# A change to a kernel

A Trainium2 kernel in Tile for eight cores. Each change is traced through the code before it is run; then its result is given, and at the end why.

## The inputs

From the reference program:

~~~python
kernel_name = 'mk_vit_tower_d1_tok_img1024_r4_f1b3a9'
~~~

The reference program's inputs, by name, type and shape, before any split over the cores:

~~~text
x: bfloat16 [32, 3, 96, 96]
L0_tok_W: bfloat16 [256, 768]
L0_tok_b: bfloat16 [256]
L0_tok_class_token: bfloat16 [1, 1, 256]
L0_tok_pos_embedding: bfloat16 [1, 37, 256]
L0_attn_ln1_w: bfloat16 [256]
L0_attn_ln1_b: bfloat16 [256]
L0_attn_q_w: bfloat16 [256, 256]
L0_attn_q_b: bfloat16 [256]
L0_attn_k_w: bfloat16 [256, 256]
L0_attn_k_b: bfloat16 [256]
L0_attn_v_w: bfloat16 [256, 256]
L0_attn_v_b: bfloat16 [256]
L0_attn_o_w: bfloat16 [256, 256]
L0_attn_o_b: bfloat16 [256]
L0_attn_ln2_w: bfloat16 [256]
L0_attn_ln2_b: bfloat16 [256]
L0_attn_fc_w: bfloat16 [1024, 256]
L0_attn_fc_b: bfloat16 [1024]
L0_attn_proj_w: bfloat16 [256, 1024]
L0_attn_proj_b: bfloat16 [256]
L0_ffn_gate_w: bfloat16 [16, 256]
L0_ffn_Wg: bfloat16 [16, 1024, 256]
L0_ffn_Wu: bfloat16 [16, 1024, 256]
L0_ffn_Wd: bfloat16 [16, 256, 1024]
L0_ffn_Sg: bfloat16 [512, 256]
L0_ffn_Su: bfloat16 [512, 256]
L0_ffn_Sd: bfloat16 [256, 512]
~~~

## The kernel

This version passes the check below.

~~~python
from concourse import mybir
import concourse.bass as bass
BF = mybir.dt.bfloat16
F32 = mybir.dt.float32
I32 = mybir.dt.int32
ALU = mybir.AluOpType
AF = mybir.ActivationFunctionType
ET = mybir.EngineType
AX = mybir.AxisListType.X
EPS = 1e-5
ALL = [list(range(8))]
LNEXP = "natural_log_exp_and_others"
GELU = "gelu_and_others"
def input_shard_spec():
    r = ("core_a", "core_b", "hbm")
    return {
        "x": (r, None, None, None),
        "L0_ffn_Wg": (r, None, None),
        "L0_ffn_Wu": (r, None, None),
        "L0_ffn_Wd": (r, None, None),
    }
def kernel(tc, ins, outs):
    nc = tc.nc
    with tc.sbuf_pool(name="sb", bufs=1) as sb, tc.psum_pool(name="ps", bufs=1) as ps:
        with tc.manual_schedule(engines={ET.PE, ET.Activation, ET.DVE}):
            body(tc, nc, sb, ps, ins, outs)
def body(tc, nc, sb, ps, ins, outs):
    V, A, G, T = nc.vector, nc.scalar, nc.gpsimd, nc.tensor
    def ap(n):
        h = ins[n]
        return h[tuple(slice(None) for _ in h.shape)]
    def t(shape, dt, name):
        return sb.tile(shape, dt, name=name)
    cnt = [0]
    cur = []
    def open_m(name, bufs):
        cm = tc.psum_pool(name=name, bufs=1)
        cur[:] = [cm, cm.__enter__(), bufs]
    def close_m():
        cur[0].__exit__(None, None, None)
    def pm(name):
        cnt[0] += 1
        return cur[1].tile([128, 512], F32, name=f"{name}{cnt[0]}", tag="m", bufs=cur[2])
    open_m("ma", 5)
    def ptw():
        cnt[0] += 1
        return ps.tile([128, 1024], BF, name=f"tw{cnt[0]}", tag="tw", bufs=1)
    def pw():
        cnt[0] += 1
        return ps.tile([128, 1024], BF, name=f"w{cnt[0]}", tag="w", bufs=2)
    def mm(out, lhsT, rhs, start, stop):
        return T.matmul(out, lhsT=lhsT, rhs=rhs, start=start, stop=stop, skip_group_check=True)
    def act(out, in_, func, **kw):
        return A.activation(out=out, in_=in_, func=func, **kw)
    A.preload_act_table_set(LNEXP)
    wz = t([128, 512], BF, "wz")
    V.memset(wz[:], 0.0)
    def warm(n, tag="tw"):
        cnt[0] += 1
        d = ps.tile([128, 512], F32, name=f"warm{cnt[0]}", tag=tag, bufs=1 if tag == "tw" else 2)
        for _ in range(n):
            mm(d[:], wz[:, 0:128], wz[:], True, True)
    def keep(z, n):
        for _ in range(n):
            mm(z[:], wz[:, 0:128], wz[:], False, False)
    idt = t([128, 128], BF, "idt")
    G.memset(idt[:], 0.0)
    G.affine_select(out=idt[:], in_=idt[:], pattern=[[-1, 128]], compare_op=ALU.not_equal, fill=1.0, base=0, channel_multiplier=1)
    Pm = t([39, 148], BF, "Pm")
    G.memset(Pm[:], 0.0)
    G.affine_select(out=Pm[:, 0:144], in_=Pm[:, 0:144], pattern=[[0, 4], [-1, 36]], compare_op=ALU.not_equal, fill=1.0, base=-1, channel_multiplier=1)
    G.affine_select(out=Pm[:, 0:144], in_=Pm[:, 0:144], pattern=[[0, 144]], compare_op=ALU.not_equal, fill=1.0, base=-37, channel_multiplier=1)
    G.affine_select(out=Pm[:, 144:148], in_=Pm[:, 144:148], pattern=[[0, 4]], compare_op=ALU.not_equal, fill=1.0, base=0, channel_multiplier=1)
    G.affine_select(out=Pm[:, 144:148], in_=Pm[:, 144:148], pattern=[[0, 4]], compare_op=ALU.not_equal, fill=1.0, base=-38, channel_multiplier=1)
    ones1 = t([1, 160], BF, "ones1")
    V.memset(ones1[:], 1.0)
    epst = t([128, 2], F32, "epst")
    V.memset(epst[:, 0:1], EPS)
    V.memset(epst[:, 1:2], EPS * EPS)
    def nat(name):
        return sb.tile([128, 4096], BF, name=name, tag=name[:3], bufs=1)
    xr = t([72, 16, 96], BF, "xr")
    nc.sync.dma_start(out=xr[:].rearrange("k p w -> k (p w)"), in_=ap("x").rearrange("b c (g p) w -> (b c g) (p w)", g=6))
    Wn = t([128, 2, 768], BF, "Wn")
    nc.sync.dma_start(out=Wn[:], in_=ap("L0_tok_W").rearrange("(h d) k -> d h k", h=2))
    ld = lambda out, in_: nc.sync.dma_start(out=out, in_=in_)
    posb = t([39, 256], BF, "posb")
    ld(posb[0:37, :], ap("L0_tok_pos_embedding")[0])
    ld(posb[37:38, :], ap("L0_tok_b").unsqueeze(0))
    ld(posb[38:39, :], ap("L0_tok_class_token")[0])
    qkvn = t([128, 3, 2, 256], BF, "qkvn")
    bqkv = t([1, 768], BF, "bqkv")
    for i, n in enumerate("qkv"):
        ld(qkvn[:, i], ap(f"L0_attn_{n}_w").rearrange("(h d) k -> d h k", h=2))
    for i, n in enumerate("qkv"):
        ld(bqkv[0:1, i * 256:i * 256 + 256], ap(f"L0_attn_{n}_b").unsqueeze(0))
    lnv = t([8, 128], BF, "lnv")
    for i, n in enumerate(["ln1_w", "ln1_b", "ln2_w", "ln2_b"]):
        ld(lnv[2 * i:2 * i + 2, :], ap("L0_attn_" + n).rearrange("(h d) -> h d", h=2))
    on = t([128, 2, 256], BF, "on")
    ld(on[:], ap("L0_attn_o_w").rearrange("(h d) k -> d h k", h=2))
    fcn = sb.tile([128, 8, 256], BF, name="fcn", tag="fcn", bufs=1)
    ld(fcn[:], ap("L0_attn_fc_w").rearrange("(c d) k -> d c k", d=128))
    pjn = sb.tile([128, 2, 1024], BF, name="pjn", tag="pjn", bufs=1)
    ld(pjn[:], ap("L0_attn_proj_w").rearrange("(h d) k -> d h k", h=2))
    ob = t([1, 256], BF, "ob")
    ld(ob[:], ap("L0_attn_o_b").unsqueeze(0))
    fcb = t([1, 1024], BF, "fcb")
    ld(fcb[:], ap("L0_attn_fc_b").unsqueeze(0))
    pjb = t([1, 256], BF, "pjb")
    ld(pjb[:], ap("L0_attn_proj_b").unsqueeze(0))
    gan = t([16, 256], BF, "gan")
    ld(gan[:], ap("L0_ffn_gate_w"))
    Wgt, Wut = nat("Wgn"), nat("Wun")
    Wgn = Wgt[:].rearrange("p (e c k) -> p e c k", e=2, c=8)
    Wun = Wut[:].rearrange("p (e c k) -> p e c k", e=2, c=8)
    Wdn = t([128, 2, 2, 1024], BF, "Wdn")
    Sgn = t([128, 4, 256], BF, "Sgn")
    Sun = t([128, 4, 256], BF, "Sun")
    Sdn = t([128, 2, 512], BF, "Sdn")
    for e in range(2):
        nc.sync.dma_start(out=Wgn[:, e], in_=ap("L0_ffn_Wg")[e].rearrange("(c d) k -> d c k", d=128))
        nc.sync.dma_start(out=Wun[:, e], in_=ap("L0_ffn_Wu")[e].rearrange("(c d) k -> d c k", d=128))
    nc.sync.dma_start(out=Sgn[:], in_=ap("L0_ffn_Sg").rearrange("(c d) k -> d c k", d=128))
    nc.sync.dma_start(out=Sun[:], in_=ap("L0_ffn_Su").rearrange("(c d) k -> d c k", d=128))
    nc.sync.dma_start(out=Sdn[:], in_=ap("L0_ffn_Sd").rearrange("(h d) k -> d h k", h=2))
    for e in range(2):
        nc.sync.dma_start(out=Wdn[:, e], in_=ap("L0_ffn_Wd")[e].rearrange("(h d) k -> d h k", h=2))
    units = []
    def evac(i, out, in_):
        if i % 2 == 0:
            V.tensor_copy(out=out, in_=in_)
        else:
            A.copy(out=out, in_=in_)
    def queue(dst, blocks):
        for k in range(0, len(blocks), 4):
            units.append((dst, k * 128, blocks[k:k + 4]))
    def pmb():
        cnt[0] += 1
        return cur[1].tile([128, 1024], BF, name=f"mw{cnt[0]}", tag="m", bufs=cur[2])
    def bg_pe(n=2, pool=pw):
        pt = pool()
        todo = [units.pop(0) for _ in range(n)]
        for j, src in enumerate(b for u in todo for b in u[2]):
            T.transpose(pt[:, j * 128:j * 128 + 128], src, idt[:])
        return pt, todo
    def bg_ev(eng, work):
        pt, todo = work
        assert all(u[0] is todo[0][0] for u in todo)
        k, n = todo[0][1], 512 * len(todo)
        evac(eng, todo[0][0][:, k:k + n], pt[:, 0:n])
    def bg(eng, n=2):
        bg_ev(eng, bg_pe(n))
    woT = t([128, 2, 256], BF, "woT")
    fcT = t([128, 8, 2, 128], BF, "fcT")
    pjT = t([128, 8, 256], BF, "pjT")
    WgT = t([128, 2, 8, 2, 128], BF, "WgT")
    WuT = t([128, 2, 8, 2, 128], BF, "WuT")
    WdT = t([128, 2, 8, 256], BF, "WdT")
    SgT = t([128, 4, 2, 128], BF, "SgT")
    SuT = t([128, 4, 2, 128], BF, "SuT")
    SdT = t([128, 4, 256], BF, "SdT")
    queue(fcT[:].rearrange("p c k n -> p (c k n)"), [fcn[:, c, kh * 128:kh * 128 + 128] for c in range(8) for kh in range(2)])
    queue(woT[:].rearrange("p k n -> p (k n)"), [on[:, dh, kh * 128:kh * 128 + 128] for kh in range(2) for dh in range(2)])
    queue(pjT[:].rearrange("p c d -> p (c d)"), [pjn[:, dh, c * 128:c * 128 + 128] for c in range(8) for dh in range(2)])
    for e in range(2):
        for dst, src in ((WgT, Wgn), (WuT, Wun)):
            queue(dst[:, e].rearrange("p c k n -> p (c k n)"), [src[:, e, c, kh * 128:kh * 128 + 128] for c in range(8) for kh in range(2)])
    queue(SgT[:].rearrange("p c k n -> p (c k n)"), [Sgn[:, c, kh * 128:kh * 128 + 128] for c in range(4) for kh in range(2)])
    queue(SuT[:].rearrange("p c k n -> p (c k n)"), [Sun[:, c, kh * 128:kh * 128 + 128] for c in range(4) for kh in range(2)])
    queue(SdT[:].rearrange("p c d -> p (c d)"), [Sdn[:, dh, c * 128:c * 128 + 128] for c in range(4) for dh in range(2)])
    for e in range(2):
        queue(WdT[:, e].rearrange("p c d -> p (c d)"), [Wdn[:, e, dh, c * 128:c * 128 + 128] for c in range(8) for dh in range(2)])
    warm(6)
    xo = t([72, 6, 16, 16], BF, "xo")
    xrv = xr[:].rearrange("k p (g q) -> k g p q", g=6)
    V.tensor_copy(out=xo[:, :, 0:8], in_=xrv[:, :, 0:8])
    A.copy(out=xo[:, 2:6, 8:16], in_=xrv[:, 2:6, 8:16])
    V.tensor_copy(out=xo[:, 0:2, 8:16], in_=xrv[:, 0:2, 8:16])
    xs = t([128, 2, 3, 148], BF, "xs")
    WT = t([128, 6, 256], BF, "WT")
    for ph in range(2):
        pt = pw()
        for g in range(6):
            T.transpose(pt[:, g * 72:g * 72 + 72], xo[:, g, 8 * ph:8 * ph + 8].rearrange("k p q -> k (p q)"), idt[0:72, 0:72])
        for c in range(3):
            evac(ph + c, xs[:, ph, c, 0:144].rearrange("p (b h g) -> p b h g", b=4, h=6),
                 pt[:, 0:432].rearrange("p (g b c h) -> p c b h g", g=6, b=4, c=3)[:, c])
    for i in range(3):
        pt = cur[1].tile([128, 1024], BF, name=f"wt{i}", tag="m", bufs=5)
        for j in range(2):
            for h in range(2):
                T.transpose(pt[:, j * 256 + h * 128:j * 256 + h * 128 + 128], Wn[:, h, (2 * i + j) * 128:(2 * i + j) * 128 + 128], idt[:])
        evac(i, WT[:, 2 * i:2 * i + 2].rearrange("p k d -> p (k d)"), pt[:, 0:512])
    wt4 = cur[1].tile([128, 1024], BF, name="wt4", tag="m", bufs=5)
    h0p = [pm("h0")[0:74, 0:256] for _ in range(2)]
    for g in range(2):
        mm(h0p[g], Pm[:, g * 74:g * 74 + 74], posb[:], True, False)
        n = 74 if g == 0 else 70
        for k in range(6):
            mm(h0p[g][0:n], xs[:, k % 2, k // 2, g * 74:g * 74 + n], WT[:, k], False, k == 5)
    wqkv = t([128, 2, 768], BF, "wqkv")
    wtl = []
    for i in range(3):
        pt = pw() if i < 2 else wt4
        wtl.append(pt)
        for kh in range(2):
            for dh in range(2):
                T.transpose(pt[:, kh * 256 + dh * 128:kh * 256 + dh * 128 + 128], qkvn[:, i, dh, kh * 128:kh * 128 + 128], idt[:])
    zA, zB = pm("zA"), pm("zB")
    pt = ptw()
    T.transpose(pt[:, 0:8], lnv[:], idt[0:8, 0:8])
    mm(zA[:], ones1[:, 0:128], bqkv[:, 0:512], True, False)
    for j in range(4):
        mm(zB[32 * j:32 * j + 32, :], ones1[:, 128:160], bqkv[:, 256:768], True, False)
    def stats(src, name):
        st = t([74, 2, 6], F32, name + "st")
        mv = t([74, 2, 2], F32, name + "mv")
        return st, mv
    def stat(src, st, mv, g):
        V.bn_stats(out=st[:, g], in_=src[g] if isinstance(src, list) else src[:, g])
        V.bn_aggr(out=mv[:, g], in_=st[:, g])
    lt = t([74, 2], F32, "lt")
    def rstd(mv, r, g, scale=1.0, bias=0):
        act(lt[:, g:g + 1], mv[:, g, 1:2], AF.Ln, scale=scale, bias=epst[0:74, bias:bias + 1])
        return act(r[:, g:g + 1], lt[:, g:g + 1], AF.Exp, scale=-0.5)
    def add_ln(x, a, b, st, mv, r):
        for g in range(2):
            V.tensor_tensor(out=x[:, g], in0=a[:, g], in1=b[g], op=ALU.add)
        for g in range(2):
            V.bn_stats(out=st[:, g], in_=x[:, g])
        for g in range(2):
            V.bn_aggr(out=mv[:, g], in_=st[:, g])
        act(lt[:], mv[:, :, 1], AF.Ln, scale=1.0, bias=epst[0:74, 0:1])
        act(r[:], lt[:], AF.Exp, scale=-0.5)
    st1, mv1 = stats(h0p, "l1")
    r1, r1x = t([74, 2], F32, "r1"), t([74, 2], F32, "r1x")
    xn = t([74, 2, 256], BF, "xn")
    h0 = t([74, 2, 256], F32, "h0")
    x1 = t([74, 2, 256], F32, "x1")
    for g in range(2):
        stat(h0p, st1, mv1, g)
        rstd(mv1, r1, g, 1.0 + EPS, 1)
    lnT = t([128, 8], F32, "lnT")
    V.tensor_copy(out=lnT[:], in_=pt[:, 0:8])
    def wq(i, eng):
        evac(eng, wqkv[:, :, i * 256:i * 256 + 256], wtl[i][:, 0:512].rearrange("p (k d) -> p k d", k=2))
    for g in range(2):
        V.tensor_scalar(out=xn[:, g], in0=h0p[g], scalar1=mv1[:, g, 0:1], scalar2=r1[:, g:g + 1], op0=ALU.subtract, op1=ALU.mult)
    wq(2, 1)
    wq(0, 1)
    wq(1, 1)
    keep(zA, 2)
    def featmajor(src, dst, wi, vonly=False):
        pt = ptw()
        for g in range(2):
            for kh in range(2):
                T.transpose(pt[:, kh * 148 + g * 74:kh * 148 + g * 74 + 74], src[:, g, kh * 128:kh * 128 + 128], idt[0:74, 0:74])
        for kh in range(2):
            s = pt[:, kh * 148:kh * 148 + 148]
            d = dst[:, kh, 0:148]
            if wi is None:
                if kh == 0:
                    V.tensor_copy(out=dst[:, :, 0:148], in_=pt[:, 0:296].rearrange("p (k n) -> p k n", k=2))
            elif kh == 0 or vonly:
                V.tensor_scalar(out=d, in0=s, scalar1=lnT[:, wi + kh:wi + kh + 1], scalar2=lnT[:, wi + 2 + kh:wi + 3 + kh], op0=ALU.mult, op1=ALU.add)
            else:
                act(d, s, AF.Identity, scale=lnT[:, wi + 1:wi + 2], bias=lnT[:, wi + 3:wi + 4])
    xnT = t([128, 2, 160], BF, "xnT")
    G.memset(xnT[:, :, 148:160], 0.0)
    featmajor(xn, xnT, 0, True)
    zV = pm("zV")
    mm(zV[:, 0:256], ones1[:, 0:128], bqkv[:, 512:768], True, False)
    for j in range(4):
        mm(zV[32 * j:32 * j + 32, 256:320], ones1[:, 128:160], bqkv[:, 64 * j:64 * j + 64], False, False)
    bg(0)
    for kh in range(2):
        mm(zA[:], xnT[:, kh, 0:128], wqkv[:, kh, 0:512], False, kh == 1)
    for kh in range(2):
        for j in range(4):
            mm(zB[32 * j:32 * j + 32, :], xnT[:, kh, 128:160], wqkv[:, kh, 256:768], False, kh == 1)
    for kh in range(2):
        mm(zV[:, 0:256], xnT[:, kh, 0:128], wqkv[:, kh, 512:768], False, kh == 1)
    for kh in range(2):
        for j in range(4):
            mm(zV[32 * j:32 * j + 32, 256:320], xnT[:, kh, 128:160], wqkv[:, kh, 64 * j:64 * j + 64], False, kh == 1)
    def phi_exp(z, n, name):
        e = t([128, n], BF, name + "e")
        act(e[:], z, AF.Exp)
        return e
    def phi_min(e):
        V.tensor_scalar(out=e[:], in0=e[:], scalar1=1.0, scalar2=None, op0=ALU.min)
    def phi(z, e, n, name):
        r = t([128, n], BF, name)
        V.scalar_tensor_tensor(out=r[:], in0=z, scalar=1.0, in1=e[:], op0=ALU.add, op1=ALU.max)
        return r
    vA = t([128, 17, 16], BF, "vA")
    vB = t([128, 17, 16], BF, "vB")
    G.memset(vA[:, 16, :], 1.0)
    G.memset(vB[:, 16, :], 1.0)
    eA = phi_exp(zA[:], 512, "qkA")
    ekB = phi_exp(zB[:, 0:256], 256, "kB")
    eqB = phi_exp(zV[:, 256:320], 64, "qB")
    A.copy(out=vA[:, 0:16, :], in_=zV[:, 0:256].rearrange("p (h e) -> p e h", h=16))
    A.copy(out=vB[:, 0:16, :], in_=zB[:, 256:512].rearrange("p (h e) -> p e h", h=16))
    bg(1)
    for g in range(2):
        A.copy(out=h0[:, g], in_=h0p[g])
    w1 = bg_pe(1)
    w2 = bg_pe(2, ptw)
    phi_min(eA)
    phi_min(ekB)
    qkA = phi(zA[:], eA, 512, "qkA")
    phi_min(eqB)
    jobs = [(qkA[:, 64 * c:64 * c + 64], qkA[:, 256:512], vA, V) for c in range(4)]
    prs, p2s, Sbs = {}, {}, {}
    def prod1(n):
        q, k, v, E = jobs[n]
        pr = sb.tile([128, 4, 16, 16], BF, name=f"pr{n}", tag="pr", bufs=5)
        E.tensor_tensor(out=pr[:], in0=q.rearrange("p (h d) -> p h d", h=4).unsqueeze(2).to_broadcast([128, 4, 16, 16]),
                        in1=k.rearrange("p (h d) -> p h d", h=16).unsqueeze(1).to_broadcast([128, 4, 16, 16]), op=ALU.mult)
        prs[n] = pr
    def sum1(n, S):
        for d in range(16):
            mm(S, idt[:], prs[n][:].rearrange("p h g d -> p (h g) d")[:, :, d], d == 0, d == 15)
        Sb = t([128, 4, 16], BF, f"Sb{n}")
        A.copy(out=Sb[:].rearrange("p h g -> p (h g)"), in_=S)
        Sbs[n] = Sb
    def prod2(n):
        q, k, v, E = jobs[n]
        p2 = sb.tile([128, 4, 17, 16], BF, name=f"p2{n}", tag="p2", bufs=5)
        E.tensor_tensor(out=p2[:], in0=Sbs[n][:].unsqueeze(2).to_broadcast([128, 4, 17, 16]),
                        in1=v[:].unsqueeze(1).to_broadcast([128, 4, 17, 16]), op=ALU.mult)
        p2s[n] = p2
    atA = t([128, 256], BF, "atA")
    atB = t([128, 64], BF, "atB")
    NDs = []
    def sum2(n):
        ND = pm("ND")
        NDs.append(ND)
        for d in range(16):
            mm(ND[:, 0:68], idt[:], p2s[n][:].rearrange("p h e g -> p (h e) g")[:, :, d], d == 0, d == 15)
    def norm(n):
        ndv = NDs[n][:, 0:68].rearrange("p (h e) -> p h e", e=17)
        rc = t([128, 4], F32, f"rc{n}")
        V.reciprocal(out=rc[:], in_=ndv[:, :, 16])
        at = atA[:, 64 * n:64 * n + 64] if n < 4 else atB[:]
        V.tensor_tensor(out=at.rearrange("p (h e) -> p h e", e=16), in0=ndv[:, :, 0:16], in1=rc[:].unsqueeze(2).to_broadcast([128, 4, 16]), op=ALU.mult)
    prod1(0)
    kB = phi(zB[:, 0:256], ekB, 256, "kB")
    qB = phi(zV[:, 256:320], eqB, 64, "qB")
    jobs.append((qB[:], kB[:], vB, G))
    prod1(4)
    sum1(0, pm("S")[:, 0:64])
    bg_ev(1, w1)
    w3 = bg_pe()
    prod1(1)
    prod1(2)
    sum1(1, pm("S")[:, 0:64])
    bg_ev(1, w3)
    prod2(0)
    prod1(3)
    sum1(2, pm("S")[:, 0:64])
    w3 = bg_pe()
    prod2(1)
    sum1(4, pm("S")[:, 0:64])
    prod2(4)
    sum1(3, pm("S")[:, 0:64])
    for g in range(2):
        rstd(mv1, r1x, g)
    for g in range(2):
        G.tensor_scalar(out=x1[:, g], in0=h0[:, g], scalar1=mv1[:, g, 0:1], scalar2=r1x[:, g:g + 1], op0=ALU.subtract, op1=ALU.mult)
    bg_ev(1, w2)
    prod2(2)
    prod2(3)
    bg_ev(0, w3)
    sum2(0)
    w4 = bg_pe()
    norm(0)
    sum2(1)
    bg_ev(1, w4)
    norm(1)
    w5 = bg_pe()
    sum2(2)
    bg_ev(0, w5)
    norm(2)
    sum2(3)
    norm(3)
    op = [pm("op")[0:74, 0:256] for _ in range(2)]
    sum2(4)
    norm(4)
    aT = t([128, 2, 148], BF, "aT")
    pt = ptw()
    for kh in range(2):
        T.transpose(pt[:, kh * 128:kh * 128 + 128], atA[:, kh * 128:kh * 128 + 128], idt[:])
    mm(op[0], ones1[:, 0:74], ob[:], True, False)
    V.tensor_copy(out=aT[:, :, 0:128], in_=pt[:, 0:256].rearrange("p (k n) -> p k n", k=2))
    ptb = pw()
    T.transpose(ptb[0:64, 0:128], atB[:], idt[:])
    T.transpose(ptb[64:128, 0:128], atB[:], idt[:])
    mm(op[1], ones1[:, 0:74], ob[:], True, False)
    for kh in range(2):
        mm(op[0], aT[:, kh, 0:74], woT[:, kh], False, kh == 1)
    bv = ptb[:, 0:128].rearrange("p (a b n) -> p a b n", a=2, b=2)
    V.tensor_copy(out=aT[0:64, :, 128:148], in_=bv[0:64, :, 0, 0:20])
    V.tensor_copy(out=aT[64:128, :, 128:148], in_=bv[64:128, :, 1, 0:20])
    x2 = t([74, 2, 256], F32, "x2")
    st2, mv2 = stats(x2, "l2")
    r2 = t([74, 2], F32, "r2")
    xn2 = t([74, 2, 256], BF, "xn2")
    for kh in range(2):
        mm(op[1], aT[:, kh, 74:148], woT[:, kh], False, kh == 1)
    works = [bg_pe(), bg_pe()]
    warm(1)
    z = [pm("z") for _ in range(3)]
    zg_ = ((0, 3), (3, 6), (6, 8))
    gaT = t([128, 2, 16], BF, "gaT")
    pt = ptw()
    for kh in range(2):
        T.transpose(pt[:, kh * 16:kh * 16 + 16], gan[:, kh * 128:kh * 128 + 128], idt[0:16, 0:16])
    for i, (c0, c1) in enumerate(zg_):
        for c in range(c0, c1):
            mm(z[i][:, (c - c0) * 148:(c - c0) * 148 + 148], fcb[:, c * 128:c * 128 + 128], ones1[:, 0:148], c == c0, False)
    add_ln(x2, x1, op, st2, mv2, r2)
    V.tensor_copy(out=gaT[:].rearrange("p k e -> p (k e)"), in_=pt[:, 0:32])
    A.preload_act_table_set(GELU)
    bg_ev(1, works[0])
    for g in range(2):
        V.tensor_scalar(out=xn2[:, g], in0=x2[:, g], scalar1=mv2[:, g, 0:1], scalar2=r2[:, g:g + 1], op0=ALU.subtract, op1=ALU.mult)
    hx = t([74, 2, 256], F32, "hx")
    G.tensor_tensor(out=hx[:], in0=h0[:], in1=x2[:], op=ALU.add)
    warm(3)
    xn2T = t([128, 2, 148], BF, "xn2T")
    featmajor(xn2, xn2T, 4, True)
    bg_ev(0, works[1])
    gT = t([128, 8, 148], BF, "gT")
    sel = t([4, 128], BF, "sel")
    G.memset(sel[:], 0.0)
    for b in (0, -2):
        G.affine_select(out=sel[:], in_=sel[:], pattern=[[-1, 2], [0, 64]], compare_op=ALU.not_equal, fill=1.0, base=b, channel_multiplier=1)
    blk = t([128, 128], BF, "blk")
    G.memset(blk[:], 0.0)
    G.memset(blk[0:64, 0:64], 1.0)
    G.memset(blk[64:128, 64:128], 1.0)
    ji = t([128, 1], I32, "ji")
    G.iota(ji[0:64], pattern=[[0, 1]], base=0, channel_multiplier=1)
    G.iota(ji[64:128], pattern=[[0, 1]], base=0, channel_multiplier=1)
    jf = t([128, 1], F32, "jf")
    V.tensor_copy(out=jf[:], in_=ji[:])
    th0 = t([128, 1], F32, "th0")
    de = t([128, 1], F32, "de")
    ti = t([128, 1], I32, "ti")
    V.tensor_scalar(out=ti[:], in0=ji[:], scalar1=24, scalar2=1 << 23, op0=ALU.logical_shift_left, op1=ALU.bitwise_or)
    V.tensor_scalar(out=th0[:], in0=ti[:].bitcast(F32), scalar1=1.0, scalar2=None, op0=ALU.mult)
    nz = t([128, 1], F32, "nz")
    V.tensor_scalar(out=nz[:], in0=jf[:], scalar1=0.5, scalar2=None, op0=ALU.is_gt)
    V.tensor_tensor(out=th0[:], in0=th0[:], in1=nz[:], op=ALU.mult)
    n1 = t([128, 1], F32, "n1")
    V.tensor_scalar(out=n1[:], in0=jf[:], scalar1=1.5, scalar2=-0.25, op0=ALU.is_gt, op1=ALU.mult)
    V.tensor_scalar(out=n1[:], in0=n1[:], scalar1=1.0, scalar2=None, op0=ALU.add)
    V.tensor_tensor(out=de[:], in0=th0[:], in1=n1[:], op=ALU.mult)
    dB = t([128, 4, 128], BF, "dB")
    V.tensor_scalar(out=dB[:, 0], in0=blk[:], scalar1=de[:], scalar2=None, op0=ALU.mult)
    W2 = t([128, 4, 2], BF, "W2")
    for i in range(1, 4):
        V.tensor_scalar(out=dB[:, i], in0=blk[:], scalar1=3.0 / 64 ** i, scalar2=None, op0=ALU.mult)
    for i in range(4):
        V.tensor_copy(out=W2[:, i], in_=dB[:, i, 0:128:64])
    cj = t([128, 4], F32, "cj")
    base = 1.0
    cfin = 1.0 - sum(3.0 / 64 ** i for i in range(1, 4))
    for i in range(1, 4):
        V.tensor_scalar(out=cj[:, i:i + 1], in0=jf[:], scalar1=3.0 / 64 ** i, scalar2=1.0 - sum(3.0 / 64 ** q for q in range(1, i)), op0=ALU.mult, op1=ALU.add)
    id4 = idt[0:4, 0:4]
    onesb = t([128, 128], BF, "onesb")
    G.memset(onesb[:], 1.0)
    tri = t([128, 128], BF, "tri")
    G.memset(tri[:], 1.0)
    G.affine_select(out=tri[:], in_=tri[:], pattern=[[1, 128]], compare_op=ALU.is_ge, fill=0.0, base=0, channel_multiplier=-1)
    ioi = t([128, 148], I32, "ioi")
    G.iota(ioi[:], pattern=[[1, 148]], base=1, channel_multiplier=0)
    iob = t([128, 148], BF, "iob")
    G.tensor_copy(out=iob[:], in_=ioi[:])
    selc = t([18, 9, 2, 64], BF, "selc")
    G.memset(selc[:], 0.0)
    G.affine_select(out=selc[:].rearrange("p c e j -> p (c e) j"), in_=selc[:].rearrange("p c e j -> p (c e) j"), pattern=[[-1, 18], [0, 64]], compare_op=ALU.not_equal, fill=1.0, base=0, channel_multiplier=1)
    selq = t([4, 2, 64], BF, "selq")
    G.memset(selq[:], 0.0)
    for b in (0, -2):
        G.affine_select(out=selq[:, :, 21], in_=selq[:, :, 21], pattern=[[-1, 2]], compare_op=ALU.not_equal, fill=1.0, base=b, channel_multiplier=1)
    is1 = t([128, 1], F32, "is1")
    G.memset(is1[0:64], 0.0)
    G.memset(is1[64:128], 1.0)
    jp = t([128, 3], F32, "jp")
    for q in range(3):
        V.tensor_scalar(out=jp[:, q:q + 1], in0=jf[:], scalar1=float(64 * q + 1), scalar2=None, op0=ALU.add)
    for i, (c0, c1) in enumerate(zg_):
        for c in range(c0, c1):
            o = z[i][:, (c - c0) * 148:(c - c0) * 148 + 148]
            for kh in range(2):
                mm(o, fcT[:, c, kh], xn2T[:, kh], False, kh == 1)
        act(gT[:, c0:c1].rearrange("p c n -> p (c n)"), z[i][:, 0:(c1 - c0) * 148], AF.Gelu)
    A.preload_act_table_set(LNEXP)
    pp = [pm("pp")[0:74, 0:256] for _ in range(2)]
    for g in range(2):
        mm(pp[g], ones1[:, 0:74], pjb[:], True, False)
    for cs in ((0, 1, 2), (3, 4, 5), (6, 7)):
        for g in range(2):
            for c in cs:
                mm(pp[g], gT[:, c, g * 74:g * 74 + 74], pjT[:, c], False, c == 7)
    works = [bg_pe(), bg_pe(), bg_pe(2, pmb)]
    h1 = t([74, 2, 256], F32, "h1")
    h1b = t([74, 2, 256], BF, "h1b")
    st3, mv3 = stats(h1, "l3")
    r3 = t([74, 2], F32, "r3")
    hn = t([74, 2, 256], BF, "hn")
    warm(1)
    add_ln(h1, hx, pp, st3, mv3, r3)
    for w_ in works[:2]:
        bg_ev(1, w_)
    wk3 = works[2]
    G.tensor_copy(out=h1b[:], in_=h1[:])
    for g in range(2):
        V.tensor_scalar(out=hn[:, g], in0=h1[:, g], scalar1=mv3[:, g, 0:1], scalar2=r3[:, g:g + 1], op0=ALU.subtract, op1=ALU.mult)
    hna = t([128, 9, 256], BF, "hna")
    with tc.collective(replica_groups=ALL, shared_outs=[hna[:]], sems=1) as cc:
        (s,) = cc.sems
        k = cc.remote_dma_broadcast_einops(hna[0:74, 0:8, :], hn[:, 0, :], remote_sem=s, repeat="R p f -> S p R f")
        k = cc.remote_dma_broadcast_einops(hna[74:128, 0:8, :], hn[0:54, 1, :], remote_sem=s, repeat="R p f -> S p R f")
        k = cc.remote_dma_broadcast_einops(hna[:, 8, :], hn[54:70, 1, :], remote_sem=s, repeat="R p f -> S (R p) f")
        cc.wait_inc(s, 48, acquire=[hna[:]])
    hnT = t([128, 2, 148], BF, "hnT")
    featmajor(hn, hnT, None, True)
    work = bg_pe()
    lg = pm("lg")[0:74, 0:32].rearrange("p (g e) -> p g e", g=2)
    for g in range(2):
        for kh in range(2):
            mm(lg[:, g], hnT[:, kh, g * 74:g * 74 + 74], gaT[:, kh], kh == 0, kh == 1)
    nmx = t([74, 2], F32, "nmx")
    V.tensor_reduce(out=nmx[:], in_=lg, axis=AX, op=ALU.max, negate=True)
    bg_ev(0, work)
    warm(4)
    ex = t([74, 2, 16], F32, "ex")
    sm = t([74, 2], F32, "sm")
    for g in range(2):
        act(ex[:, g], lg[:, g], AF.Exp, bias=nmx[:, g:g + 1], accum_out=sm[:, g:g + 1])
    bg_ev(1, wk3)
    V.reciprocal(out=sm[:], in_=sm[:])
    wt = t([74, 2, 8, 2, 2], BF, "wt")
    hi = wt[:, :, :, 0, :]
    lo_ = wt[:, :, :, 1, :]
    exv = ex[:].rearrange("p g (s e) -> p g s e", e=2)
    V.tensor_tensor(out=hi, in0=exv, in1=sm[:].unsqueeze(2).unsqueeze(3).to_broadcast([74, 2, 8, 2]), op=ALU.mult)
    for g in range(2):
        V.scalar_tensor_tensor(out=lo_[:, g], in0=exv[:, g], scalar=sm[:, g:g + 1], in1=hi[:, g], op0=ALU.mult, op1=ALU.subtract)
    bg(1)
    pt = ptw()
    for g in range(2):
        T.transpose(pt[0:32, g * 74:g * 74 + 74], wt[:, g].rearrange("p s t e -> p (s t e)"), idt[0:74, 0:74])
    wT = t([32, 148], BF, "wT")
    V.tensor_copy(out=wT[:], in_=pt[0:32, 0:148])
    key = t([4, 8, 148], BF, "key")
    with tc.collective(replica_groups=ALL, shared_outs=[key[:]], sems=1) as cc:
        (s,) = cc.sems
        cc.remote_dma_broadcast_einops(key[:], wT[:], remote_sem=s, rearrange="R (S q) n -> S q R n")
        cc.wait_inc(s, 16, acquire=[key[:]])
    bg(1)
    warm(2)
    close_m()
    open_m("mb", 1)
    La, Lb = (cur[1].tile([128, 1024], F32, name=n) for n in ("La", "Lb"))
    for i, l in enumerate((La, Lb)):
        mm(l[:, 0:512], sel[:], key[:, 4 * i:4 * i + 4, 0:128], True, True)
        mm(l[:, 512:592], sel[:], key[:, 4 * i:4 * i + 4, 128:148], True, True)
    klo = t([4, 8, 16], BF, "klo")
    G.tensor_copy(out=klo[:], in_=key[:, :, 128:144])
    kt = pm("kt")
    kv = kt[:, 0:36].rearrange("p (c q) -> p c q", q=4)
    ktb = t([128, 9, 4], BF, "ktb")
    ktf = t([128, 9, 2], F32, "ktf")
    KP = 148.0 - 592 / 2.0
    junk1 = t([128, 592], BF, "junk1")
    junk2 = t([128, 592], BF, "junk2")
    msk = t([128, 4], BF, "msk")
    lo = t([128, 1], F32, "lo")
    lo2 = t([128, 2], F32, "lo2")
    sp, sp2 = kt[:, 128:144], kt[:, 64:66]
    tcur = th0
    for it in range(4):
        cd = t([128, 1], F32, f"cd{it}")
        ca = t([128, 1], F32, f"ca{it}")
        V.tensor_scalar(out=junk1[:], in0=La[:, 0:592], scalar1=tcur[:], scalar2=KP, op0=ALU.is_ge, op1=ALU.subtract, accum_out=cd[:])
        if it == 0:
            for c in range(9):
                lhs = key[:, c, 0:128] if c < 8 else klo[:].rearrange("p r i -> p (r i)")
                mm(kv[:, c], lhs, id4, True, True)
        work = bg_pe()
        warm(2 if it in (1, 2) else 1)
        act(junk2[:], Lb[:, 0:592], AF.Sign, scale=-1.0, bias=tcur[:], accum_out=ca[:])
        if it == 0:
            A.copy(out=ktb[:], in_=kv)
            G.tensor_tensor(out=ktf[:], in0=ktb[:, :, 0:2], in1=ktb[:, :, 2:4], op=ALU.add)
        if it == 3:
            A.preload_act_table_set(GELU)
        bg_ev(1, work)
        if it == 3:
            warm(2)
        V.scalar_tensor_tensor(out=msk[:, it:it + 1], in0=ca[:], scalar=-0.5, in1=cd[:], op0=ALU.mult, op1=ALU.is_ge)
        tn = t([128, 1], F32, f"tn{it}")
        if it == 0:
            mm(sp[:, 0:1], dB[:, 0], msk[:, 0:1], True, True)
            mm(sp2, msk[:, 0:1].to_broadcast([128, 128]), W2[:, 0], True, True)
            V.tensor_copy(out=lo[:], in_=sp[:, 0:1])
            V.tensor_tensor(out=tn[:], in0=cj[:, 1:2], in1=lo[:], op=ALU.mult)
            V.tensor_copy(out=lo2[:], in_=sp2)
        elif it < 3:
            for i in range(1, it + 1):
                mm(sp[:, it:it + 1], dB[:, i], msk[:, i:i + 1], i == 1, i == it)
            V.tensor_scalar(out=tn[:], in0=sp[:, it:it + 1], scalar1=cj[:, it + 1:it + 2], scalar2=lo[:], op0=ALU.add, op1=ALU.mult)
        tcur = tn
    for i in range(1, 4):
        mm(sp[:, 10:12], msk[:, i:i + 1].to_broadcast([128, 128]), W2[:, i], i == 1, i == 3)
    warm(2)
    thr = t([128, 2], F32, "thr")
    V.scalar_tensor_tensor(out=thr[:], in0=sp[:, 10:12], scalar=cfin, in1=lo2[:], op0=ALU.add, op1=ALU.mult)
    mk = t([128, 10, 2], BF, "mk")
    G.memset(mk[:, 9], 0.0)
    V.tensor_tensor(out=mk[:, 0:9], in0=ktf[:], in1=thr[:].unsqueeze(1).to_broadcast([128, 9, 2]), op=ALU.is_ge)
    close_m()
    open_m("mc", 5)
    pin = pm("pin")
    pv = pin[:, 0:20].rearrange("p (c e) -> p c e", e=2)
    mm(pin[:, 0:20], tri[:], mk[:].rearrange("p c e -> p (c e)"), True, False)
    for s_ in range(1, 10):
        mm(pv[:, s_:10], onesb[:], mk[:, 0:10 - s_], False, s_ == 9)
    warm(2)
    pos = t([128, 18], BF, "pos")
    V.tensor_tensor(out=pos[:], in0=pin[:, 0:18], in1=mk[:, 0:9].rearrange("p c e -> p (c e)"), op=ALU.mult)
    posd = t([128, 18, 2], BF, "posd")
    V.tensor_copy(out=posd[:], in_=pos[:].unsqueeze(2).to_broadcast([128, 18, 2]))
    ncl = t([128, 2], F32, "ncl")
    pt = ptw()
    T.transpose(pt[0:18, 0:128], pos[:], idt[:])
    oh = nat("Wgn_oh")[:, 0:2664].rearrange("p (c j) -> p c j", c=18)
    def onehot(c0, c1):
        n = c1 - c0
        V.tensor_tensor(out=oh[:, c0:c1].rearrange("p c (a b) -> p c a b", b=2),
                        in0=iob[:].rearrange("p (a b) -> p a b", b=2).unsqueeze(1).to_broadcast([128, n, 74, 2]),
                        in1=posd[:, c0:c1].unsqueeze(2).to_broadcast([128, n, 74, 2]), op=ALU.is_equal)
    onehot(0, 4)
    posT = t([18, 128], BF, "posT")
    A.copy(out=posT[:], in_=pt[0:18, 0:128])
    A.copy(out=ncl[:], in_=pin[:, 18:20])
    for c0, c1 in ((4, 8), (8, 13), (13, 18)):
        onehot(c0, c1)
    ga = [pm("ga"), pm("ga")]
    def gather(kh, c):
        mm(ga[kh][:, 0:296], hna[:, c, kh * 128:kh * 128 + 128], oh[:, 2 * c:2 * c + 2].rearrange("p e j -> p (e j)"), c == 0, c == 8)
    for c0, c1 in ((0, 2), (2, 4), (4, 6), (6, 9)):
        for kh in range(2):
            for c in range(c0, c1):
                gather(kh, c)
    pra, prb, prc = [ps.tile([128, 512], F32, name="pr" + k, tag=g_, bufs=n_) for k, g_, n_ in (("a", "tw", 1), ("b", "w", 2), ("c", "w", 2))]
    posr = t([128, 1184], BF, "posr")
    def posrow(o, c0, c1):
        for c in range(c0, c1):
            mm(o[:, (c - c0) * 128:(c - c0) * 128 + 128], selc[:, c].rearrange("p e j -> p (e j)"), posT[:], True, True)
    nt = t([128, 1], F32, "nt")
    G.tensor_tensor(out=nt[:], in0=ncl[:, 1:2], in1=ncl[:, 0:1], op=ALU.subtract)
    G.tensor_tensor(out=nt[:], in0=nt[:], in1=is1[:], op=ALU.mult)
    G.tensor_tensor(out=nt[:], in0=nt[:], in1=ncl[:, 0:1], op=ALU.add)
    G.tensor_scalar(out=nt[:], in0=nt[:], scalar1=-1.0, scalar2=148.0, op0=ALU.mult, op1=ALU.add)
    ohT = nat("Wun_ohT")[:, 0:3552].rearrange("p (q n) -> p q n", q=3)
    xg = t([128, 2, 2, 150], BF, "xg")
    G.memset(xg[:, :, :, 148], 0.0)
    for e in range(2):
        G.tensor_copy(out=xg[:, :, e, 149], in_=hnT[:, :, 144])
    posrow(pra, 0, 4)
    V.tensor_copy(out=xg[:, 0, :, 0:148], in_=ga[0][:, 0:296].rearrange("p (e j) -> p e j", e=2))
    A.copy(out=xg[:, 1, :, 0:148], in_=ga[1][:, 0:296].rearrange("p (e j) -> p e j", e=2))
    hT = t([128, 2, 8, 192], BF, "hT")
    def side_pe(i):
        if i == 0:
            posrow(prb, 4, 8)
            posrow(prc, 8, 9)
        if i == 1:
            for e in range(2):
                for c in range(9):
                    mm(wsp[:, 2 * e:2 * e + 2], oh[:, 2 * c + e, 0:128], ktb[:, c, e:4:2], c == 0 and e == 0, c == 8)
    def side_ev(i):
        if i == 0:
            A.copy(out=posr[:, 0:512], in_=pra[:])
            V.tensor_copy(out=posr[:, 1024:1152], in_=prc[:, 0:128])
            V.tensor_scalar(out=posr[:, 1152:1184], in0=iob[:, 0:32], scalar1=nt[:], scalar2=150.0, op0=ALU.is_le, op1=ALU.mult)
        if i == 1:
            A.copy(out=posr[:, 512:1024], in_=prb[:])
        if 2 <= i < 5:
            V.tensor_scalar(out=ohT[:, i - 2], in0=posr[:], scalar1=jp[:, i - 2:i - 1], scalar2=None, op0=ALU.is_equal)
    G.memset(hT[:, :, :, 150:192], 0.0)
    for e in range(2):
        for c0, c1 in ((0, 3), (3, 6), (6, 8)):
            n = (c1 - c0) * 150
            zg, zu = pm("zg"), pm("zu")
            for z, w in ((zg, WgT), (zu, WuT)):
                for c in range(c0, c1):
                    for kh in range(2):
                        mm(z[:, (c - c0) * 150:(c - c0) * 150 + 150], w[:, e, c, kh], xg[:, kh, e], kh == 0, kh == 1)
            i = e * 3 + c0 // 3
            if i == 1:
                wsp = ps.tile([128, 512], F32, name="wsp", tag="tw", bufs=1)
            side_pe(i)
            gl = sb.tile([128, 450], BF, name=f"gl{e}{c0}", tag="gl", bufs=3)
            act(gl[:, 0:n], zg[:, 0:n], AF.Gelu)
            V.tensor_tensor(out=hT[:, e, c0:c1, 0:150], in0=gl[:, 0:n].rearrange("p (c n) -> p c n", n=150), in1=zu[:, 0:n].rearrange("p (c n) -> p c n", n=150), op=ALU.mult)
            side_ev(i)
    for e in range(2):
        mm(wsp[64 * e:64 * e + 64, 4:5], selq[:, e], key[:, 0, 144:145], False, False)
        mm(wsp[64 * e:64 * e + 64, 5:6], onesb[0:1, 0:64], idt[0:1, 1:2], False, False)
        for c in range(9):
            mm(wsp[64 * e:64 * e + 20, 4:6], oh[:, 2 * c + e, 128:148], ktb[:, c, e:4:2], False, c == 8)
    ws = t([128, 6], F32, "ws")
    V.tensor_copy(out=ws[:], in_=wsp[:, 0:6])
    wsel = t([128, 3], F32, "wsel")
    for e in range(2):
        for q in range(2):
            V.tensor_tensor(out=wsel[64 * e:64 * e + 64, q:q + 1], in0=ws[64 * q:64 * q + 64, 2 * e:2 * e + 1], in1=ws[64 * q:64 * q + 64, 2 * e + 1:2 * e + 2], op=ALU.add)
    V.tensor_tensor(out=wsel[:, 2:3], in0=ws[:, 4:5], in1=ws[:, 5:6], op=ALU.add)
    eo = t([128, 3, 256], BF, "eo")
    for q, (j0, m) in enumerate(((0, 64), (64, 64), (128, 64))):
        eop = pm("eop")
        for c in range(8):
            for e in range(2):
                mm(eop[64 * e:64 * e + m, 0:256], hT[:, e, c, j0:j0 + m], WdT[:, e, c], c == 0, c == 7)
        V.tensor_scalar(out=eo[:, q], in0=eop[:, 0:256], scalar1=wsel[:, q:q + 1], scalar2=None, op0=ALU.mult)
    hsT = t([128, 4, 148], BF, "hsT")
    def shared(c0):
        zg, zu = pm("sg"), pm("su")
        for z, w in ((zg, SgT), (zu, SuT)):
            for c in range(c0, c0 + 2):
                for kh in range(2):
                    mm(z[:, (c - c0) * 148:(c - c0) * 148 + 148], w[:, c, kh], hnT[:, kh], kh == 0, kh == 1)
        gs = sb.tile([128, 450], BF, name=f"gs{c0}", tag="gl", bufs=3)
        act(gs[:, 0:296], zg[:, 0:296], AF.Gelu)
        V.tensor_tensor(out=hsT[:, c0:c0 + 2].rearrange("p c n -> p (c n)"), in0=gs[:, 0:296], in1=zu[:, 0:296], op=ALU.mult)
    shared(0)
    part = t([128, 2, 8, 128], BF, "part")
    partB = t([128, 256], BF, "partB")
    partC = t([32, 256], BF, "partC")
    for h in range(2):
        for c in (0, 4):
            sc = pm("sc")
            for b in range(4):
                for q in range(3):
                    mm(sc[:, b * 128:b * 128 + 128], ohT[:, q, (c + b) * 128:(c + b) * 128 + 128], eo[:, q, 128 * h:128 * h + 128], q == 0, q == 2)
            evac(c // 4, part[:, h, c:c + 4].rearrange("p c d -> p (c d)"), sc[:])
    sc = pm("sc")
    for q in range(3):
        mm(sc[:, 0:256], ohT[:, q, 1024:1152], eo[:, q], q == 0, q == 2)
    mm(sc[0:32, 256:512], ohT[:, 2, 1152:1184], eo[:, 2], True, True)
    V.tensor_copy(out=partB[:], in_=sc[:, 0:256])
    A.copy(out=partC[:], in_=sc[0:32, 256:512])
    shared(2)
    RA = [t([128, 8, 128], BF, f"RA{h}") for h in range(2)]
    RB = t([128, 256], BF, "RB")
    RC = t([32, 256], BF, "RC")
    OH = [sb.tile([128, 8, 256], BF, name=f"OA{h}", tag=("fcn", "pjn")[h], bufs=1) for h in range(2)]
    OB = t([20, 8, 256], BF, "OB")
    with tc.collective(replica_groups=ALL, shared_outs=[RA[0][:], RA[1][:], RB[:], RC[:], OH[0][:], OH[1][:], OB[:]], sems=6) as cc:
        s, s3, s2, *so = cc.sems
        cc.remote_dma_broadcast_einops(RA[0][:], part[:, 0], remote_sem=s, rearrange="R p S f -> S p R f")
        cc.remote_dma_broadcast_einops(RA[1][:], part[:, 1], remote_sem=s3, rearrange="R p S f -> S p R f")
        cc.remote_dma_broadcast_einops(RB[:], partB[:], remote_sem=s2, rearrange="R (S p) f -> S (R p) f")
        cc.remote_dma_broadcast_einops(RC[:], partC[:], remote_sem=s2, rearrange="R (S p) f -> S (R p) f")
        cc.wait_inc(s, 16, acquire=[RA[0][:]])
        cc.wait_inc(s3, 16, acquire=[RA[1][:]])
        cc.wait_inc(s2, 32, acquire=[RB[:], RC[:]])
        assert not units, len(units)
        sBw = t([128, 8, 20], BF, "sBw")
        sCw = t([32, 8, 20], BF, "sCw")
        G.memset(sBw[:], 0.0)
        G.memset(sCw[:], 0.0)
        G.affine_select(out=sBw[:], in_=sBw[:], pattern=[[-16, 8], [-1, 20]], compare_op=ALU.not_equal, fill=1.0, base=0, channel_multiplier=1)
        G.affine_select(out=sCw[:], in_=sCw[:], pattern=[[-4, 8], [-1, 20]], compare_op=ALU.not_equal, fill=1.0, base=16, channel_multiplier=1)
        G.memset(sBw[:, :, 16:20], 0.0)
        G.memset(sCw[:, :, 0:16], 0.0)
        sB = t([128, 20], BF, "sB")
        sC = t([32, 20], BF, "sC")
        for dst, src in ((sB, sBw), (sC, sCw)):
            G.tensor_tensor(out=src[:, 0:4], in0=src[:, 0:4], in1=src[:, 4:8], op=ALU.add)
            G.tensor_tensor(out=src[:, 0:2], in0=src[:, 0:2], in1=src[:, 2:4], op=ALU.add)
            G.tensor_tensor(out=dst[:], in0=src[:, 0], in1=src[:, 1], op=ALU.add)
        shf = t([74, 128], BF, "shf")
        G.memset(shf[:], 0.0)
        G.affine_select(out=shf[:], in_=shf[:], pattern=[[-1, 128]], compare_op=ALU.not_equal, fill=1.0, base=74, channel_multiplier=1)
        fpA = [pm(f"fpA{h}")[:, 0:128] for h in range(2)]
        fpB = pm("fpB")[0:20, 0:256]
        def base(h):
            d = slice(128 * h, 128 * h + 128)
            mm(fpA[h], idt[0:74, :], h1b[:, 0, d], True, False)
            mm(fpA[h], shf[:], h1b[:, 1, d], False, False)
            for c in range(2):
                mm(fpA[h], hsT[:, c, 0:128], SdT[:, c, d], False, False)
        FA = [t([128, 128], BF, f"FA{h}") for h in range(2)]
        FB = t([20, 256], BF, "FB")
        base(0)
        for h in range(2):
            for r in range(8):
                mm(fpA[h], idt[:], RA[h][:, r], False, False)
            for c in range(2, 4):
                mm(fpA[h], hsT[:, c, 0:128], SdT[:, c, 128 * h:128 * h + 128], False, c == 3)
            evac(h, FA[h][:], fpA[h])
            if h == 0:
                base(1)
        mm(fpB, idt[0:74, 54:74], h1b[:, 1], True, False)
        for c in range(4):
            mm(fpB, hsT[:, c, 128:148], SdT[:, c], False, False)
        mm(fpB, sB[:], RB[:], False, False)
        mm(fpB, sC[:], RC[:], False, True)
        V.tensor_copy(out=FB[:], in_=fpB)
        for h in range(2):
            for k in range(2):
                cc.remote_dma_broadcast_einops(OH[k][64 * k:64 * k + 64, :, 128 * h:128 * h + 128], FA[h][64 * k:64 * k + 64], remote_sem=so[k], repeat="R p f -> S p R f")
        cc.remote_dma_broadcast_einops(OB[:], FB[:], remote_sem=so[2], repeat="R p f -> S p R f")
        cc.wait_inc(so[0], 32, acquire=[OH[0][:]])
        cc.wait_inc(so[1], 32, acquire=[OH[1][:]])
        cc.wait_inc(so[2], 16, acquire=[OB[:]])
    o = outs[0][:, :, :].rearrange("(r b) n d -> b n r d", b=4)
    nc.sync.dma_start(out=o[0, 1:37], in_=OH[0][0:36])
    A.dma_start(out=o[1, 1:29], in_=OH[0][36:64])
    nc.sync.dma_start(out=o[1, 29:37], in_=OH[1][64:72])
    A.dma_start(out=o[2, 1:37], in_=OH[1][72:108])
    nc.sync.dma_start(out=o[3, 1:21], in_=OH[1][108:128])
    A.dma_start(out=o[3, 21:37], in_=OB[0:16])
    nc.sync.dma_start(out=o[:, 0], in_=OB[16:20])
    close_m()
~~~

## The check

Each version is built for the chip and then run in the instruction-level simulator with its race detector on. The run must end, and the outputs must be finite and agree with the reference within bounds. A version can fail by a data race, a semaphore race, a deadlock, NaN or inf, wrong values, a read of memory that it has not written, or a refusal by the build. The simulator fills memory that was never written with NaN and refuses most reads of bytes that still belong to an earlier tile. Tile gives a tile its slot at its first write; tiles of one tag take their slots in the order in which the code first writes them, while other ready work may be reordered; a deadlock over slots is found when the kernel is built.

## Change 1, to the kernel above

~~~diff
--- before.py
+++ after.py
@@ -481,13 +481,14 @@
     G.iota(ioi[:], pattern=[[1, 148]], base=1, channel_multiplier=0)
     iob = t([128, 148], BF, "iob")
     G.tensor_copy(out=iob[:], in_=ioi[:])
-    selc = t([18, 9, 2, 64], BF, "selc")
-    G.memset(selc[:], 0.0)
-    G.affine_select(out=selc[:].rearrange("p c e j -> p (c e) j"), in_=selc[:].rearrange("p c e j -> p (c e) j"), pattern=[[-1, 18], [0, 64]], compare_op=ALU.not_equal, fill=1.0, base=0, channel_multiplier=1)
     selq = t([4, 2, 64], BF, "selq")
     G.memset(selq[:], 0.0)
     for b in (0, -2):
         G.affine_select(out=selq[:, :, 21], in_=selq[:, :, 21], pattern=[[-1, 2]], compare_op=ALU.not_equal, fill=1.0, base=b, channel_multiplier=1)
+    m20 = t([128, 1], F32, "m20")
+    G.memset(m20[:], 0.0)
+    G.memset(m20[0:20], 1.0)
+    G.memset(m20[64:84], 1.0)
     is1 = t([128, 1], F32, "is1")
     G.memset(is1[0:64], 0.0)
     G.memset(is1[64:128], 1.0)
@@ -634,14 +635,15 @@
     for s_ in range(1, 10):
         mm(pv[:, s_:10], onesb[:], mk[:, 0:10 - s_], False, s_ == 9)
     warm(2)
-    pos = t([128, 18], BF, "pos")
-    V.tensor_tensor(out=pos[:], in0=pin[:, 0:18], in1=mk[:, 0:9].rearrange("p c e -> p (c e)"), op=ALU.mult)
+    pos = t([128, 2, 9], BF, "pos")
+    V.tensor_tensor(out=pos[:].rearrange("p e c -> p c e"), in0=pv[:, 0:9], in1=mk[:, 0:9], op=ALU.mult)
     posd = t([128, 18, 2], BF, "posd")
-    V.tensor_copy(out=posd[:], in_=pos[:].unsqueeze(2).to_broadcast([128, 18, 2]))
+    V.tensor_copy(out=posd[:].rearrange("p (c e) d -> p c e d", e=2), in_=pos[:].rearrange("p e c -> p c e").unsqueeze(3).to_broadcast([128, 9, 2, 2]))
     ncl = t([128, 2], F32, "ncl")
     pt = ptw()
-    T.transpose(pt[0:18, 0:128], pos[:], idt[:])
-    oh = nat("Wgn_oh")[:, 0:2664].rearrange("p (c j) -> p c j", c=18)
+    T.transpose(pt[0:18, 0:128], pos[:].rearrange("p e c -> p (e c)"), idt[:])
+    ohn = nat("Wgn_oh")
+    oh = ohn[:, 0:2664].rearrange("p (c j) -> p c j", c=18)
     def onehot(c0, c1):
         n = c1 - c0
         V.tensor_tensor(out=oh[:, c0:c1].rearrange("p c (a b) -> p c a b", b=2),
@@ -660,11 +662,11 @@
         for kh in range(2):
             for c in range(c0, c1):
                 gather(kh, c)
-    pra, prb, prc = [ps.tile([128, 512], F32, name="pr" + k, tag=g_, bufs=n_) for k, g_, n_ in (("a", "tw", 1), ("b", "w", 2), ("c", "w", 2))]
     posr = t([128, 1184], BF, "posr")
-    def posrow(o, c0, c1):
-        for c in range(c0, c1):
-            mm(o[:, (c - c0) * 128:(c - c0) * 128 + 128], selc[:, c].rearrange("p e j -> p (e j)"), posT[:], True, True)
+    pdr = tc.dram_tile([18, 128], BF, name="pdr")
+    nc.sync.dma_start(out=pdr[:], in_=posT[:])
+    for e in range(2):
+        (nc.sync, nc.scalar)[e].dma_start(out=posr[64 * e:64 * e + 64, 0:1152], in_=pdr[9 * e:9 * e + 9].rearrange("c n -> (c n)").unsqueeze(0).to_broadcast([64, 1152]))
     nt = t([128, 1], F32, "nt")
     G.tensor_tensor(out=nt[:], in0=ncl[:, 1:2], in1=ncl[:, 0:1], op=ALU.subtract)
     G.tensor_tensor(out=nt[:], in0=nt[:], in1=is1[:], op=ALU.mult)
@@ -675,25 +677,16 @@
     G.memset(xg[:, :, :, 148], 0.0)
     for e in range(2):
         G.tensor_copy(out=xg[:, :, e, 149], in_=hnT[:, :, 144])
-    posrow(pra, 0, 4)
+    wsp = ps.tile([128, 512], F32, name="wsp", tag="tw", bufs=1)
+    for e in range(2):
+        for c in range(9):
+            mm(wsp[:, 2 * e:2 * e + 2], oh[:, 2 * c + e, 0:128], ktb[:, c, e:4:2], c == 0 and e == 0, c == 8)
     V.tensor_copy(out=xg[:, 0, :, 0:148], in_=ga[0][:, 0:296].rearrange("p (e j) -> p e j", e=2))
     A.copy(out=xg[:, 1, :, 0:148], in_=ga[1][:, 0:296].rearrange("p (e j) -> p e j", e=2))
     hT = t([128, 2, 8, 192], BF, "hT")
-    def side_pe(i):
-        if i == 0:
-            posrow(prb, 4, 8)
-            posrow(prc, 8, 9)
+    def side_ev(i):
         if i == 1:
-            for e in range(2):
-                for c in range(9):
-                    mm(wsp[:, 2 * e:2 * e + 2], oh[:, 2 * c + e, 0:128], ktb[:, c, e:4:2], c == 0 and e == 0, c == 8)
-    def side_ev(i):
-        if i == 0:
-            A.copy(out=posr[:, 0:512], in_=pra[:])
-            V.tensor_copy(out=posr[:, 1024:1152], in_=prc[:, 0:128])
             V.tensor_scalar(out=posr[:, 1152:1184], in0=iob[:, 0:32], scalar1=nt[:], scalar2=150.0, op0=ALU.is_le, op1=ALU.mult)
-        if i == 1:
-            A.copy(out=posr[:, 512:1024], in_=prb[:])
         if 2 <= i < 5:
             V.tensor_scalar(out=ohT[:, i - 2], in0=posr[:], scalar1=jp[:, i - 2:i - 1], scalar2=None, op0=ALU.is_equal)
     G.memset(hT[:, :, :, 150:192], 0.0)
@@ -706,25 +699,27 @@
                     for kh in range(2):
                         mm(z[:, (c - c0) * 150:(c - c0) * 150 + 150], w[:, e, c, kh], xg[:, kh, e], kh == 0, kh == 1)
             i = e * 3 + c0 // 3
-            if i == 1:
-                wsp = ps.tile([128, 512], F32, name="wsp", tag="tw", bufs=1)
-            side_pe(i)
             gl = sb.tile([128, 450], BF, name=f"gl{e}{c0}", tag="gl", bufs=3)
             act(gl[:, 0:n], zg[:, 0:n], AF.Gelu)
             V.tensor_tensor(out=hT[:, e, c0:c1, 0:150], in0=gl[:, 0:n].rearrange("p (c n) -> p c n", n=150), in1=zu[:, 0:n].rearrange("p (c n) -> p c n", n=150), op=ALU.mult)
             side_ev(i)
-    for e in range(2):
-        mm(wsp[64 * e:64 * e + 64, 4:5], selq[:, e], key[:, 0, 144:145], False, False)
-        mm(wsp[64 * e:64 * e + 64, 5:6], onesb[0:1, 0:64], idt[0:1, 1:2], False, False)
-        for c in range(9):
-            mm(wsp[64 * e:64 * e + 20, 4:6], oh[:, 2 * c + e, 128:148], ktb[:, c, e:4:2], False, c == 8)
-    ws = t([128, 6], F32, "ws")
-    V.tensor_copy(out=ws[:], in_=wsp[:, 0:6])
+    for c in range(9):
+        for e in range(2):
+            x_ = 2 * c * 148 + 128 + 84 * e
+            mm(wsp[:, 4 + 2 * e:6 + 2 * e], ohn[:, x_:x_ + 128], ktb[:, c, e:4:2], False, c == 8)
+    mm(wsp[:, 8:9], selq[:].rearrange("p e j -> p (e j)"), key[:, 0, 144:145], False, True)
+    ws = t([128, 9], F32, "ws")
+    V.tensor_copy(out=ws[:], in_=wsp[:, 0:9])
     wsel = t([128, 3], F32, "wsel")
-    for e in range(2):
+    wt2 = t([128, 1], F32, "wt2")
+    for e in range(2):
+        h_ = slice(64 * e, 64 * e + 64)
         for q in range(2):
-            V.tensor_tensor(out=wsel[64 * e:64 * e + 64, q:q + 1], in0=ws[64 * q:64 * q + 64, 2 * e:2 * e + 1], in1=ws[64 * q:64 * q + 64, 2 * e + 1:2 * e + 2], op=ALU.add)
-    V.tensor_tensor(out=wsel[:, 2:3], in0=ws[:, 4:5], in1=ws[:, 5:6], op=ALU.add)
+            V.tensor_tensor(out=wsel[h_, q:q + 1], in0=ws[64 * q:64 * q + 64, 2 * e:2 * e + 1], in1=ws[64 * q:64 * q + 64, 2 * e + 1:2 * e + 2], op=ALU.add)
+    for e in range(2):
+        h_ = slice(64 * e, 64 * e + 64)
+        V.tensor_tensor(out=wt2[h_], in0=ws[h_, 4 + 2 * e:5 + 2 * e], in1=ws[h_, 5 + 2 * e:6 + 2 * e], op=ALU.add)
+    V.scalar_tensor_tensor(out=wsel[:, 2:3], in0=wt2[:], scalar=m20[:], in1=ws[:, 8:9], op0=ALU.mult, op1=ALU.add)
     eo = t([128, 3, 256], BF, "eo")
     for q, (j0, m) in enumerate(((0, 64), (64, 64), (128, 64))):
         eop = pm("eop")
~~~

### Trace

1. Hunks in diff order.
 - `selc` and its fill go. `m20` [128,1] F32 is added on GpSimd.
 - `pos` becomes [128,2,9]; `posd` and the transpose follow its new order. `ohn = nat("Wgn_oh")` is now a name for the whole 4096-column tile, and `oh` is its first 2664 columns.
 - `pra, prb, prc` (tags tw, w) and `posrow` go. `pdr` in DRAM [18,128] is added, with one store and two broadcast loads into `posr[:, 0:1152]`.
 - `wsp` (tag tw) moves ahead of the expert loop, with its 18 matmuls.
 - `side_pe` goes. `side_ev` keeps the tail write and the compares.
 - The tail matmuls of `wsp` become 128 wide, in columns 4:8, and the class-token matmul goes to column 8. `ws` is [128,9]; `wt2` and a masked sum build `wsel[:, 2:3]`.

2. Order of `pos`. Is the value still the position times the mask? `pv[:, 0:9]` is [128,9,2] over `pin[:, 0:18]`, `mk[:, 0:9]` is [128,9,2], and the output is `pos` viewed as p c e with steps 1 and 9. Element (c,e) lands at flat 9e+c. `posd` at flat 2c+e, d takes `pos[p,e,c]`, so posd[0]=(c0,e0), posd[1]=(c0,e1), posd[17]=(c8,e1). `onehot` reads `posd[:, c0:c1]` in the old order, so `oh` is unchanged. Only one of the two inputs of the multiply is in PSUM, which the Trainium skill's PSUM page permits.

3. Transpose and DRAM trip. `posT` row r is 9e+c. `pdr[9 * e:9 * e + 9]` flattened gives column c*128+n = row 9e+c, partition n. For e=0 this fills `posr[0:64, 0:1152]`, for e=1 `posr[64:128, 0:1152]`. The removed version put row 2c+e of the old order at column c*128+n on half e: the same value. Sizes: 9*128 = 1152, matching the broadcast shape [64,1152].

4. Who orders the DRAM trip? `posT` is written by `A.copy(out=posT[:], in_=pt[0:18, 0:128])`, then read by the store on the sync queue; the loads read `pdr`. The Trainium skill's DMA page says queue order does not order dependent DMAs, so a completion wait is required. `pdr` is a tile made through `tc`, and its accesses are recorded like those of other tiles, so the waits are generated. The load on `nc.scalar` sits after the `posT` copy in Activation's written order and waits for a store that needs only that copy. No cycle arises there.

5. `posr` completeness. Columns 0:1152 come from DMA on both halves. Columns 1152:1184 come from `side_ev(1)`. The first read of `posr[:]` is at i=2 on DVE, after i=1. `nt` and `iob` are written earlier. All 1184 columns have a writer before that read.

6. PSUM slots. Tag tw has one buffer. Its sequence is: warm(2), then `pt` for the `pos` transpose (read by the `posT` copy), then `wsp`. The first `wsp` matmul on PE follows the gathers, and the slot frees after the `posT` copy on Activation, which depends only on the transpose. Later tw users: none appear after `wsp` in the printed code, since `warm` and `ptw` are not called again. Tag w loses `prb` and `prc`, and no later read of them remains.

7. Accumulation bits in `wsp`. The matmul e=0,c=0 has start True and writes 128 partitions, clearing the bits of the whole bank. Columns 2:4 first come with start False and find clear bits, so they overwrite; c=1..8 add. Columns 4:6, 6:8 and 8 behave the same way. No other start True touches this bank, so columns 0:9 are all written before `V.tensor_copy(out=ws[:], in_=wsp[:, 0:9])`.

8. The new stationary operand is `ohn[:, x_:x_ + 128]` with `x_ = 2 * c * 148 + 128 + 84 * e`.
 - c=0, e=0: columns 128:256. Rows 0..19 are j=128..147 of chunk 0; the rest is chunk 1.
 - c=0, e=1: x_=212, columns 212:340. Row 64 is column 276 = 148+128, which is j=128 of chunk 1; rows 64..83 are the wanted ones and rows 84..127 are columns 296:340 of chunk 2, written.
 - c=4, e=1: x_=1184+212=1396, columns 1396:1524. Chunk 9 starts at 1332, plus 128 is 1460 = 1396+64. Right.
 - c=8, e=0: x_=2368+128=2496, columns 2496:2624, inside 2664.
 - c=8, e=1: x_=2368+212=2580, columns 2580:2708.

9. Does something write columns 2664:2708 of `ohn`? `oh = ohn[:, 0:2664]` has 18*148 = 2664 columns. The four `onehot` calls cover 0:4, 4:8, 8:13 and 13:18 of it, hence exactly 0:2664. No memset of `ohn` or other use of the name is printed. The 44 columns from 2664 on therefore have no writer under that tile.

10. What do those bytes hold? `nat` uses `tag=name[:3], bufs=1`, so `Wgn_oh` takes the slot of `Wgn`, a [128,4096] tile filled by the `L0_ffn_Wg` loads. Columns 2664:2708 still hold gate weights of expert 1. They belong to the earlier tile, and the check refuses that read.

11. Does the mask rescue it? The 44 stray columns become output partitions 84..127 of columns 6:8. For e=1, `wt2[64:128]` includes them, and `m20` is 1 only on 0:20 and 64:84, so `scalar_tensor_tensor` multiplies them by 0. On finite stale weights the result would be right. The mask acts after the matmul has already read the bytes, however, so the refusal comes first; with NaN in those bytes, 0 times NaN would also stay NaN.

12. Remaining places. `selq` flattened has ones at j=21 and 85, so column 8 on partitions 21 and 85 receives the class-token key, hi and lo summed through its 4 rows as before. `hT` column 128+21 = 149 is the class token: consistent. `m20` is [128,1] F32, a legal pointer scalar. `wt2` is written on both halves before use.

13. Weighing. The slot reuse, order, bits and DRAM trip hold. The certain fault, on every schedule, is the last tail matmul (c=8, e=1) reading 44 columns past the written part of `ohn`, bytes left by `Wgn`. The forecast is a refused read of another tile's data; NaN is the lesser alternative should the bytes be treated as blank.

Verdict before the run: it reads memory that it has not written, or goes out of bounds (chance of passing: 6 in 100).

### Result

The version read memory that it had not written, or went out of bounds.

~~~text
concourse.bass_interp.WorkerFailure: Worker process crashed during simulation: 1 (exit code 1), 2 (exit code 1), 3 (exit code 1), 4 (exit code 1), 5 (exit code 1), 6 (exit code 1), 7 (exit code 1), 8 (exit code 1)
Worker 1 raised RuntimeError: Attempt to read data for sbuf tensor Wgn_oh_1146 (id: 151) accessed memory that's potentially conflicting with
- Wgn_167 (line 81, id: 24)
(The other workers' errors are in this exception's `raised`, and on stderr.)
~~~

## Trying a fix

Steps 8 to 11 found it: `Wgn_oh_1146` is `ohn`, `Wgn_167` the weight tile whose slot it takes, and the c=8, e=1 operand reads unwritten columns 2664:2708. These need finite values before that matmul; zeros suffice, as `m20` drops their results.

~~~diff
--- before.py
+++ after.py
@@ -644,4 +644,5 @@
     T.transpose(pt[0:18, 0:128], pos[:].rearrange("p e c -> p (e c)"), idt[:])
     ohn = nat("Wgn_oh")
+    V.memset(ohn[:, 2664:2708], 0.0)
     oh = ohn[:, 0:2664].rearrange("p (c j) -> p c j", c=18)
     def onehot(c0, c1):
~~~

The 44 columns gain a writer, and the last operand 2580:2708 then lies wholly in written bytes. The memset becomes the first write of `ohn`, but `onehot(0, 4)` follows on the same engine and needed the same slot, so no new cycle arises. No other operand passes 2664, and no space is added. The remaining risk is a fault in the DRAM trip or in the values of `wsel` that the refusal hid. Chance of passing: 91 in 100.

The patched version passed the check.

The run confirms that defined values in those 44 columns are enough for the simulator; the patched version was not run on a chip. The patch cures the fault and keeps all of change 1, at the price of one small Vector instruction before `onehot(0, 4)`. No other printed operand of `ohn` needs mending. The feared faults in the DRAM trip and in `wsel` did not show.

## Why change 1 failed

The deciding rule is the check's: bytes of a reused slot belong to the earlier tile until the new tile writes them, whatever is done with the result. Before the change the tail matmuls read `oh[:, 2 * c + e, 128:148]`, which stays inside what `onehot` writes.

Accumulation is per partition, so with finite leftover weights a chip would give the same `wsel`; a NaN there would survive the multiply by zero.

The trace in hindsight. The forecast was right. Steps 8 to 10 decided it, and they hold: the range of the c=8, e=1 operand, the columns that `onehot` writes, and the slot shared through `nat`. Step 11 rightly saw that the mask acts too late for the check.

Step 4 rested on accesses to `pdr` being recorded, which no printed line shows. The patched version keeps that DRAM trip, so its pass settles the doubt for the simulator.

To carry over. When a matmul operand is widened past its useful columns, compare the column range of every trip with the columns written by then under that tile. Most reads of unwritten bytes are refused where the bytes still belong to an earlier tile, and the bytes hold the NaN fill where nothing ever wrote them; masking the result afterwards mends neither.
